# A change to a kernel

A Trainium2 kernel in raw Bass. Each change is traced through the code before it is run; then its result is given, and at the end why.

## The inputs

The reference program's inputs, by name, type and shape:

~~~text
x: float32 [4, 512, 512]
fside_BxS2xS2_0: float32 [4, 512, 512]
ctx_1024: float32 [4, 512, 256]
L0_attn_q_weight: float32 [512, 512]
L0_attn_k_weight: float32 [512, 512]
L0_attn_v_weight: float32 [512, 512]
L0_attn_o_weight: float32 [512, 512]
L0_attn_q_bias: float32 [512]
L0_attn_k_bias: float32 [512]
L0_attn_v_bias: float32 [512]
L0_attn_o_bias: float32 [512]
L0_ffn_router_w: float32 [8, 512]
L0_ffn_w1: float32 [2048, 512]
L0_ffn_b1: float32 [2048]
L0_ffn_w2: float32 [512, 2048]
L0_ffn_b2: float32 [512]
~~~

## The kernel

This version passes the check below. Parts that the changes do not touch are left out, as marked.

~~~python
from contextlib import ExitStack
import concourse.bass as bass
from concourse import mybir
F32, BF16, F16, U32 = mybir.dt.float32, mybir.dt.bfloat16, mybir.dt.float16, mybir.dt.uint32
ALU, ACT, AX = mybir.AluOpType, mybir.ActivationFunctionType, mybir.AxisListType
RMAX = bass.bass_isa.ReduceOp.max
P = 128
B, S, D = 4, 512, 512
T = B * S
NT = T // P
CT = D // P
HEADS, DH = 32, 16
CHUNK = 64
NC = T // CHUNK
GH = 4
NG = HEADS // GH
NI = B * NG
# ... lines 18 to 23 stand in the diff
HALVES = ((0, 0), (0, 1), (1, 0))
E, CAP, FF = 8, 128, 2048
SLOTS = E * CAP
ST = SLOTS // P
FT = FF // P
FFH = D // 2
EPS = 1e-6
Q8 = 127.0
RING = 4
MROW = 48
# ... lines 34 to 36 left out
ROW_UNIT = 2.0 ** 12
QK_TOP = 2.0 ** 12
QK_BOUND = 1400.0 * QMAX
class Own:
    def __init__(self, eng, sem):
        self.eng, self.sem, self.n = eng, sem, 0
    def __call__(self, ins):
        self.n += 1
        ins.then_inc(self.sem, 1)
        self.eng.wait_ge(self.sem, self.n)
def decoder_kernel(nc, x, fside, ctxw, wq, wk, wv, wo, wt, brows, router, w1, b1, w2, b2, out):
    ctx = ExitStack()
    with ctx:
        def sb(name, shape, dt=F32):
            return ctx.enter_context(nc.sbuf_tensor(name, shape, dt))
        def sem(name):
            return ctx.enter_context(nc.semaphore(name))
        def dram(name, shape, dt=F32):
            return nc.dram_tensor(name, shape, dt, kind="Internal").ap()
        slab = [sb(f"slab{i}", [P, 8192]) for i in range(5)]
        WB = sb("WB", [P, 4, CT, D], BF16)
        X = slab[0][:, :].rearrange("p (t d) -> p t d", d=D)
        HT = slab[1][:, :].rearrange("p (b c t) -> p b c t", b=B, c=CT)
        QT = slab[2][:, 0:4096].bitcast(BF16).rearrange("p (b c t) -> p b c t", b=B, c=CT)
        QTF = slab[2][:, 0:4096].bitcast(BF16)
# ... lines 62 to 67 left out
        V = slab[4][:, :].rearrange("p (b g k c) -> p b g k c", b=B, g=NG, k=KB)
# ... lines 69 to 74 left out
        QP = slab[2][:, 4096:6144].bitcast(F16).rearrange("p (r h q) -> p r h q", r=RING, h=2)
        KP = slab[2][:, 6144:8192].bitcast(F16).rearrange("p (r h q) -> p r h q", r=RING, h=2)
        identh = slab[2][:, 0:64].bitcast(F16)
        PROB = slab[3][:, :].rearrange("p (k h q) -> p k h q", k=KB, h=GH)
        CTX = slab[1][:, :].rearrange("p (g q) -> p g q", q=S)
        H2 = slab[1][:, :].rearrange("p (t d) -> p t d", d=D)
        DIN = (D, FFH)
        def tiles(n, lo, width, dt=F32):
            a = slab[n][:, lo:lo + (width * 4 if dt == F32 else width * 2)]
            a = a if dt == F32 else a.bitcast(dt)
            return a.rearrange("p (t d) -> p t d", t=4)
        def turned(n, lo, w):
            return slab[n][:, lo:lo + w * 2].bitcast(BF16).rearrange("p (i t) -> p i t", i=w // P)
        LSTEPS = 2 * B
# ... lines 89 to 126 left out
        EARLY = NI - RING
        ROWS_A = (B - 1) * NG * GH
        WOT = sb("WOT", [P, CT, D])
        HB = sb("HB", [P, 4, D])
        SWV, SWO = sb("SWV", [P, D]), sb("SWO", [P, D])
        identf, ones = sb("identf", [P, P]), sb("ones", [P, P])
        identb = sb("identb", [P, P], BF16)
        LWM = [HB[:, 0], HB[:, 1]]
        CXS = HB[:, 0:2]
        VST = HB[:, 2:4].rearrange("p r (k h c) -> p r k h c", k=KB, h=GH)
        stats = sb("stats", [P, NT, 6])
        mv = sb("mv", [P, NT, 2])
        ve, rstd, half = sb("ve", [P, NT]), sb("rstd", [P, NT]), sb("half", [P, NT])
        sw, swi, wamax = sb("sw", [P, 4, CT]), sb("swi", [P, 4, CT]), sb("wamax", [P, CT])
        brow = sb("brow", [4, D])
        hot = sb("hot", [P, S], BF16)
        PARTS = 3 * NC // B
        COMB, GROUP = HB[0:8, 0, 0:64].bitcast(BF16), HB[0:4, 0, 128:256]
# ... lines 145 to 150 stand in the diff
        MS = SWV[:, 128:144].bitcast(F16)
        MS_PARTS = MS.rearrange("p (a c n) -> p c a n", a=2, c=2)
        MT = SWV[0:32, 0:128].bitcast(F16).rearrange("p (a q) -> p a q", a=2)
        rnd = sb("rnd", [P, 4])
        below = rnd[:, 2:4]
        bound, bounds, qk_scale = sb("bound", [P, 4]), sb("bounds", [P, 4]), sb("qk_scale", [P, 4])
        lr, ls, lsi = sb("lr", [P, CT]), sb("ls", [P, CT]), sb("lsi", [P, CT])
        roots = small["mx"][:, 2 * CT:4 * CT].rearrange("p (a i) -> p a i", a=2)
        lmax = small["mx"][:, 0:2 * CT].rearrange("p (a i) -> p a i", a=2)
        lsc = [small["sc"][:, 2 * CT * c:2 * CT * (c + 1)].rearrange("p (a i) -> p a i", a=2) for c in range(2)]
        lin = [small["inv"][:, 2 * CT * c:2 * CT * (c + 1)].rearrange("p (a i) -> p a i", a=2) for c in range(2)]
# ... lines 162 to 178 left out
        TOP, IDX = route(NT, E), route(NT, E, dt=U32)
# ... lines 180 to 191 left out
        dest, row, tile = (route(NT, dt=U32) for _ in range(3))
# ... lines 193 to 196 left out
        sid, src = route(ST, dt=U32), route(ST, dt=U32)
        RWRAW = route(D)
        LGT = route(S)
        assert at[0] <= 4096
        b1col = sb("b1col", [P, FT])
        fsum = small["cmax"][:, 0:3]
        fsumb = small["cmax"][:, 15:16]
        spare = small["cmax"][:, 16:17]
        ftop = small["cmax"][:, 3:6]
        froot = small["cmax"][:, 6:8]
        fbound = small["cmax"][:, 8:10]
        fw = small["cmax"][:, 10:12]
        fback1, fhid, fback2 = (small["cmax"][:, n:n + 1] for n in (12, 13, 14))
        b2row = WOT[:, 0]
        YR = WOT[:, 1:3]
# ... lines 212 to 218 stand in the diff
        BCN = B * CT * (S // CHUNK)
        def bc(ap):
            return ap.unsqueeze(2).broadcast_to([P, ap.shape[1], CHUNK])
        def by_chain(ap):
            return ap.rearrange("p (a b t) -> p a b t", a=2, b=2)
        def by_chunk(ap):
# ... lines 225 to 231 stand in the diff
        x_in = [sem(f"x_in{b}") for b in range(B)]
        w_in = [sem(f"w_in{m}") for m in range(4)]
        b_in, wt_in, dgi_ready, hot_ready, swi_ready, swi_out = (
            sem(n) for n in ("b_in", "wt_in", "dgi_ready", "hot_ready", "swi_ready", "swi_out"))
        hot_mm, dgo_ready = sem("hot_mm"), sem("dgo_ready")
        dve_own, pool_own = sem("dve_own"), sem("pool_own")
        consts = sem("consts")
        sw_ready, w_scaled, wi_ready, wb_tr, wb_out = (
            sem(n) for n in ("sw_ready", "w_scaled", "wi_ready", "wb_tr", "wb_out"))
        ve_ready, rstd_ready, rows_ready, rows_tr, rows_out = (
# ... lines 242 to 247 stand in the diff
        bound_ready, bounds_ready, scale_ready, kp_ready, identh_ready = (
            sem(n) for n in ("bound_ready", "bounds_ready", "scale_ready", "kp_ready", "identh_ready"))
        split_out = [sem(f"split_out{r}") for r in range(3)]
        v_mm, v_scaled = sem("v_mm"), sem("v_scaled")
        qk_in = [sem(f"qk_in{r}") for r in range(RING)]
        s_ready, s_free, ms_ready, mt_ready, mt_copied = (
            sem(n) for n in ("s_ready", "s_free", "ms_ready", "mt_ready", "mt_copied"))
        mrow_in = [sem("mrow_in0"), sem("mrow_in1")]
        st_ready, probs, vst_ready, pv_done, cx_copied = (
            sem(n) for n in ("st_ready", "probs", "vst_ready", "pv_done", "cx_copied"))
        cx_out = [sem("cx_out0"), sem("cx_out1")]
        den_in = [sem("den_in0"), sem("den_in1")]
        rd_ready, rb_mm = sem("rd_ready"), sem("rb_mm")
        norm_done = sem("norm_done")
        o_mm, o_scaled, x1_done = (sem(n) for n in ("o_mm", "o_scaled", "x1_done"))
        lw_in = [sem(f"lw_in{n}") for n in range(4)]
        l_xabs, l_wabs, l_h2, l_max, l_maxt, l_ratio, l_root, l_roots, l_row, l_xs, l_scale, l_xscaled, l_scaled, l_xq, l_wq, l_qt, l_rowt, l_out = (
            sem("l_" + n) for n in ("xabs", "wabs", "h2", "max", "maxt", "ratio", "root", "roots", "row", "xs", "scale", "xscaled", "scaled", "xq", "wq", "qt",
                                    "rowt", "out"))
        l_wmax, l_mm, l_h, l_silu = sem("l_wmax"), sem("l_mm"), sem("l_h"), sem("l_silu")
        x2_done, x2_out, w1_in, w2_in, b12_in, rw_in = (
            sem(n) for n in ("x2_done", "x2_out", "w1_in", "w2_in", "b12_in", "rw_in"))
        lgt_ready, logit_tr, wt_out, rwt_ready, logit_mm, lg_ready, lg_exp = (
            sem(n) for n in ("lgt_ready", "logit_tr", "wt_out", "rwt_ready", "logit_mm", "lg_ready", "lg_exp"))
        oh_ready, cum_ready, any_ready, rank_ready, place_ready, slot_mm, same_ready, tot_mm, tot_ready = (
            sem(n) for n in ("oh_ready", "cum_ready", "any_ready", "rank_ready", "place_ready", "slot_mm", "same_ready",
                             "tot_mm", "tot_ready"))
        sid_ready = sem("sid_ready")
        xg_in = [sem(f"xg_in{t}") for t in range(ST)]
        sq_ready, b1_ready, f_mm, f_sum, f_top, f_scales, wt_lo, x_lo, gelu_done, hid_lo = (
            sem(n) for n in ("sq_ready", "b1_ready", "f_mm", "f_sum", "f_top", "f_scales", "wt_lo", "x_lo", "gelu_done", "hid_lo"))
        f1_mm, gelu_out, f2_mm, y_ready, y_out = (sem(n) for n in ("f1_mm", "gelu_out", "f2_mm", "y_ready", "y_out"))
        def steps(eng, body):
            for i in range(RING):
                body(i, i)
            with eng.Fori(1, NI // RING - 1) as n:
                for r in range(RING):
                    body(n * RING + r, r)
            for i in range(NI - RING, NI):
                body(i, i % RING)
# ... lines 288 to 291 left out
        SBANKS = (0, 2)
# ... lines 293 to 307 left out
        def pairs(i, lo=0, hi=8):
            for n in range(lo, hi):
# ... lines 310 to 317 left out
        def _(sp):
# ... lines 319 to 329 left out
            sp.dma_start(brow[:, :], brows).then_inc(b_in, 16)
            for m in (2, 3):
                sp.wait_ge(wi_ready, m - 1)
# ... lines 333 to 341 left out
            def store_split(u):
                sp.wait_ge(qk_l, u + 1)
                half, m, o = u // 8, u % 2, u % 8 // 2
                for slot, part in enumerate((Q_PARTS, K_PARTS)[m]):
                    sp.dma_start(QKS[m][slot].rearrange("(b g) x h q -> (g x h) b q", b=B)[P * o:P * o + P, 2 * half:2 * half + 2],
                                 SPLIT[:, u % 3, part].rearrange("p (b q) -> p b q", b=2)).then_inc(split_out[u % 3], 16)
            for u in range(NT):
                store_split(u)
                if u == 4:
                    sp.wait_ge(kp_ready, 1)
# ... lines 352 to 366 left out
            def send_context(i, r):
                sp.wait_ge(cx_copied, i + 1)
                g = (i - r % 2) // 2 if isinstance(i, int) else (i - r % 2) * S
                for h in range(GH):
                    p0 = 64 * (r % 2) + DH * h
                    dst = CTX[p0:p0 + DH, g] if isinstance(i, int) else slab[1][p0:p0 + DH, bass.ds((i - r % 2) * (S // 2), S)]
                    sp.dma_start(dst, CXS[32 * h:32 * h + DH, r % 2]).then_inc(cx_out[r % 2], 16)
                sp.dma_start(DEN[bass.ds(i * GH, GH)], CXS[DH:P:32, r % 2]).then_inc(cx_out[r % 2], 16)
            def body(i, r):
                if exists(i + 3):
                    wait(sp, st_ready, 16 * i)
                    load_qk(i + 3, (r + 3) % RING)
                if exists(i + 1):
                    send_maxima(i + 1, r + 1)
                if not (isinstance(i, int) and i == 0):
                    send_context(i - 1, (r - 1) % RING)
# ... lines 383 to 386 left out
            send_context(NI - 1, RING - 1)
# ... lines 388 to 399 left out
            sp.dma_start(b2row, b2.unsqueeze(0).broadcast_to([P, D])).then_inc(b12_in, 16)
# ... lines 401 to 405 left out
            sp.wait_ge(logit_mm, B)
# ... lines 407 to 409 left out
        def _(pool):
# ... lines 411 to 415 left out
            nc.gpsimd.memset(ones[:, :], 1.0).then_inc(consts, 1)
            own(nc.gpsimd.memset(rnd[:, 0:1], ROUND))
            nc.gpsimd.memset(rnd[:, 1:2], -ROUND).then_inc(consts, 1)
            def diagonal(dst, scale, signal):
                nc.gpsimd.tensor_tensor(dst.rearrange("p (o q) -> p o q", q=P),
                                        identf[:, :].unsqueeze(1).broadcast_to([P, CT, P]),
                                        scale.unsqueeze(2).broadcast_to([P, CT, P]), ALU.mult).then_inc(signal, 1)
# ... lines 423 to 430 left out
            def inv_std(lo, hi, k):
                pool.wait_ge(ve_ready, k)
                r, v, h = (by_chain(a[:, :])[:, :, lo:hi] for a in (rstd, ve, half))
                nc.gpsimd.tensor_tensor(r, v, h, ALU.pow).then_inc(rstd_ready, 1)
            def quantise(k):
                pool.wait_ge(tm_ready, k)
                nc.gpsimd.partition_all_reduce(tmaxb[:, :], tm[:, :], P, RMAX).then_inc(tmax_ready, 1)
            pool.wait_ge(consts, 3)
            weight_diagonals(0)
            weight_diagonals(1)
            inv_std(0, 2, 1)
            pool.wait_ge(bound_ready, 1)
            nc.gpsimd.partition_all_reduce(bounds[:, :], bound[:, :], P, RMAX).then_inc(bounds_ready, 1)
# ... lines 444 to 452 stand in the diff
                wait(pool, pv_done, KB * (i - 1))
                src = slab[4][:, bass.ds(i * (KB * 64), KB * 64)].rearrange("p (k h j) -> p k h j", k=KB, h=GH)
                for k in range(KB):
                    ins = nc.gpsimd.tensor_copy(VST[:, r % 2, k, :, 0:DH], src[:, k])
                ins.then_inc(vst_ready, 1)
                if isinstance(i, int) and i in (EARLY, EARLY + 1):
                    n = 64 * (i - EARLY)
                    nc.gpsimd.tensor_copy(SPREAD.rearrange("p (r j) -> p r j", j=DH)[:, n:n + 64],
                                          identf[:, n:n + 64].unsqueeze(2).broadcast_to([P, 64, DH])).then_inc(consts, 1)
            steps(pool, body)
            pool.wait_ge(rb_mm, B * CT)
# ... lines 464 to 494 left out
            own(nc.gpsimd.iota(LGT[:, 0:P].bitcast(U32), pattern=[[1, P]], base=0, channel_multiplier=0))
            own(nc.gpsimd.tensor_copy(iotap, LGT[:, 0:P].bitcast(U32)))
# ... lines 497 to 500 left out
            for h in range(2):
                own(nc.gpsimd.tensor_copy(later[:, h].rearrange("p (t e) -> p t e", e=E),
                                          same.unsqueeze(1).broadcast_to([P, 2 * NT, E])))
# ... lines 504 to 514 left out
            pool.wait_ge(x2_out, 16 * B)
# ... lines 516 to 526 left out
        def _(dve):
# ... lines 528 to 530 left out
            def weight(m):
                dve.wait_ge(w_in[m], 16)
                own(nc.vector.tensor_reduce(wamax[:, :], WR[:, m % 2], AX.X, ALU.max, apply_absolute_value=True))
                own(nc.vector.tensor_scalar(sw[:, m], wamax[:, :], 1.0 / QMAX, 1e-9, ALU.mult, ALU.max))
                nc.vector.reciprocal(swi[:, m], sw[:, m]).then_inc(sw_ready, 1)
            def statistics(lo, hi):
                for t in range(lo, hi):
                    ins = nc.vector.bn_stats(stats[:, t], X[:, t])
                own(ins)
            def moments(lo, hi):
                for t in range(NT):
                    if lo <= t // KB % 2 < hi:
                        ins = nc.vector.bn_aggr(mv[:, t], stats[:, t])
                own(ins)
                nc.vector.tensor_scalar(by_chain(ve[:, :])[:, :, lo:hi], by_chain(mv[:, :, 1])[:, :, lo:hi], LN_EPS, None,
                                        ALU.add).then_inc(ve_ready, 1)
            def moments_of(b):
# ... lines 548 to 550 left out
                nc.vector.tensor_scalar(ve[:, KB * b:KB * b + KB], mv[:, KB * b:KB * b + KB, 1], LN_EPS, None,
                                        ALU.add).then_inc(ve_ready, 1)
            def normal_rows(k, tiles, first=0):
                for n, t in enumerate(tiles, first):
                    if n >= 4:
                        dve.wait_ge(rows_tr, NT * (k - 1) + n - 3)
                    nc.vector.tensor_scalar(HB[:, n % 4], X[:, t], mv[:, t, 0:1], rstd[:, t:t + 1],
                                            ALU.subtract, ALU.mult).then_inc(rows_ready, 1)
            def extremes(b):
                lo, hi = b * BCN // B, (b + 1) * BCN // B
                _, v = quantised(lo, hi)
                nc.vector.tensor_reduce(small["mx"][:, lo:hi], v, AX.X, ALU.max)
                own(nc.vector.tensor_reduce(small["mn"][:, lo:hi], v, AX.X, ALU.min))
            def bound_of_scores():
# ... lines 565 to 567 left out
                own(nc.vector.tensor_reduce(qk_scale[0:4, 0:1], brow[:, :], AX.X, ALU.max, apply_absolute_value=True))
                nc.vector.tensor_scalar(bound[0:4, 2:4], identf[0:4, 0:2], qk_scale[0:4, 0:1], None,
                                        ALU.mult).then_inc(bound_ready, 1)
            def scales_of_scores():
                dve.wait_ge(bounds_ready, 1)
                own(nc.vector.scalar_tensor_tensor(bounds[:, 0:2], bounds[:, 0:2], QK_BOUND, bounds[:, 2:4], ALU.mult, ALU.add))
                nc.vector.scalar_tensor_tensor(qk_scale[:, 2:3], bounds[:, 0:1], QK_TOP ** -2.0, bounds[:, 1:2], ALU.mult,
                                               ALU.mult).then_inc(scale_ready, 1)
                own(nc.vector.reciprocal(bounds[:, 2:4], bounds[:, 0:2]))
                own(nc.vector.tensor_scalar(qk_scale[:, 0:2], bounds[:, 2:4], QK_TOP, None, ALU.mult))
            def chunk_bias_parts(k, ps, scale, part, first=0):
                y = CBY[:, first:first + part.shape[1]]
                dve.wait_ge(cb_ready, k)
                own(nc.vector.tensor_tensor(y, ps, scale, ALU.mult))
                for g in range(2):
                    own(nc.vector.tensor_copy(part, y))
                    ins = nc.vector.scalar_tensor_tensor(part if g else y, part, below[:, g:g + 1], y, ALU.mult, ALU.add)
                    if g == 0:
                        own(ins)
                ins.then_inc(cbp_ready, 1)
# ... lines 588 to 593 stand in the diff
                own(nc.vector.tensor_tensor(flat["mn"], flat["cbias"], flat["mn"], ALU.subtract))
                own(nc.vector.tensor_tensor(flat["cmax"], flat["mx"], flat["mn"], ALU.max))
# ... lines 596 to 623 stand in the diff
                                            s0i[:, :].rearrange("p (b n) -> p b n", b=B).unsqueeze(1).broadcast_to(
                                                [P, CT, B, NC // B]), ALU.mult))
                nc.vector.tensor_copy(CBX[k - 1].rearrange("p c (b g n) -> p (c b) g n", b=B, g=4),
# ... lines 627 to 652 stand in the diff
            dve.wait_ge(hot_mm, 2)
            nc.vector.tensor_copy(hot[:, :], PS[:, 7, :]).then_inc(hot_ready, 1)
            nc.vector.tensor_copy(below[:, :], PS[:, 6, 0:2]).then_inc(hot_ready, 1)
            for b in range(B):
                dve.wait_ge(x_in[b], 16)
                statistics(KB * b, KB * b + KB)
                if b < 2:
# ... lines 660 to 668 stand in the diff
                extremes(b)
            def bias_parts():
                dve.wait_ge(swi_out, 3)
                chunk_bias_parts(1, PS[:, 5:7], SWI[:, 0:2], CBP[:, 0:2])
                chunk_bias_parts(1, PS[:, 7:8], SWI[:, 2:3], CBP[:, 2:3], 2)
            quantise(1, bias_parts)
            for m in range(2):
                ins = nc.vector.tensor_tensor(AQ[:, m], s0[:, :].unsqueeze(1).broadcast_to([P, CT, NC]),
                                              sw[:, m].unsqueeze(2).broadcast_to([P, CT, NC]), ALU.mult)
# ... lines 678 to 681 left out
            def rest(u):
                dve.wait_ge(qk_h, u + 1)
                nc.vector.tensor_tensor(SPLIT[:, u % 3, 1], XF[u % 3], SPLIT[:, u % 3, 0], ALU.subtract).then_inc(qk_l, 1)
            for u in range(NT):
# ... lines 686 to 689 left out
                ps = PS[:, qk_banks(u):qk_banks(u) + 2].rearrange("p a (n k) -> p (a n) k", k=CHUNK)
                nc.vector.tensor_tensor(by_chunk(XF[u % 3]), ps, bc(AQ[:, m, o, 16 * half:16 * half + 16]),
# ... lines 692 to 701 left out
            def maxima(i, r):
                for j, ahead, x, n in pairs(i):
                    ring, bank = (r + ahead) % RING, SBANKS[x % 2]
                    dve.wait_ge(s_ready, 8 * j + x + 1)
                    nc.vector.tensor_reduce(NM[:, ring].rearrange("p (a x) -> p a x", a=2)[:, :, x], PS[:, bank:bank + 2, :], AX.X,
                                            ALU.max, negate=True).then_inc(s_free, 1)
                    if x == 7:
# ... lines 709 to 711 left out
                        nc.vector.tensor_scalar(MS_PARTS[:, 0], nm, 1.0 / ROW_UNIT, None, ALU.mult).then_inc(ms_ready, 1)
                        dve.wait_ge(ms_ready, 2 * j + 1)
                        nc.vector.scalar_tensor_tensor(MS_PARTS[:, 1], nm, 1.0 / ROW_UNIT, MS_PARTS[:, 0], ALU.mult,
                                                       ALU.subtract).then_inc(ms_ready, 1)
                    if n == TURN_STEP and exists(i + 1):
                        turned_maxima(i + 1, (r + 1) % RING)
                if isinstance(i, int) and i == NI - 2:
                    turned_maxima(i + 1, (r + 1) % RING)
# ... lines 720 to 726 left out
            for n in range(B * CT):
                if n == 0:
                    dve.wait_ge(den_in[0], 16)
                    nc.vector.reciprocal(RECIP[0:ROWS_A], DENS[0:ROWS_A]).then_inc(rd_ready, 1)
                if n == 2 * CT:
                    dve.wait_ge(den_in[1], 16)
                    nc.vector.reciprocal(RECIP[ROWS_A:P], DENS[ROWS_A:P]).then_inc(rd_ready, 1)
# ... lines 734 to 738 left out
            def bias_parts():
                dve.wait_ge(swi_out, 4)
                chunk_bias_parts(2, PS[:, 7:8], SWIO.unsqueeze(1), CBPO.unsqueeze(1))
            quantise(2, bias_parts)
            def residual(t):
                dve.wait_ge(o_scaled, t + 1)
                nc.vector.tensor_tensor(X[:, t], X[:, t], HB[:, t % 4], ALU.add).then_inc(x1_done, 1)
# ... lines 746 to 764 left out
            def largest_of_tiles(dst, a, signal):
                own(nc.vector.tensor_tensor(a[:, 0:2], a[:, 0:2], a[:, 2:4], ALU.max))
                nc.vector.tensor_tensor(dst, a[:, 0], a[:, 1], ALU.max).then_inc(signal, 1)
# ... lines 768 to 787 left out
            def both_roots(n):
# ... lines 789 to 791 left out
                nc.vector.reciprocal(roots[:, 0, 0:ic], roots[:, 1, 0:ic]).then_inc(l_roots, 1)
# ... lines 793 to 798 left out
            def steps_of_rounding(n):
# ... lines 800 to 804 left out
                nc.vector.reciprocal(lin[c], lsc[c]).then_inc(l_scale, 1)
# ... lines 806 to 859 left out
            nc.vector.tensor_reduce(same, identf[:, :].rearrange("p (k e) -> p e k", e=E), AX.X, ALU.add).then_inc(same_ready, 1)
# ... lines 861 to 892 left out
            nc.vector.tensor_tensor(LG, LG, mxl.unsqueeze(2).broadcast_to([P, NT, E]), ALU.subtract).then_inc(lg_ready, 1)
# ... lines 894 to 942 left out
            nc.vector.tensor_scalar(src, SMETA[:, :, 0], -1.0, 0.0, ALU.add, ALU.max).then_inc(sid_ready, 1)
            own(nc.vector.tensor_reduce(SMETA[:, :, 1:4], slot[:, :, 2:RECORD].rearrange("p t (g k) -> p t g k", k=3), AX.X, ALU.add))
            own(nc.vector.tensor_scalar(cnt[:, 0:ST], SMETA[:, :, 0], 0.0, float(T + 1), ALU.is_equal, ALU.mult))
            nc.vector.scalar_tensor_tensor(sid, SMETA[:, :, 0], -1.0, cnt[:, 0:ST], ALU.add, ALU.add).then_inc(sid_ready, 1)
# ... lines 947 to 957 left out
            def low(k):
                raw, hi, lo = piece(k)
                dve.wait_ge(wt_out, k + 1)
                nc.vector.scalar_tensor_tensor(lo, raw, fw[:, k // 4:k // 4 + 1], hi, ALU.mult, ALU.subtract).then_inc(wt_lo, 1)
            low(0)
            low(1)
            def low_rows(t):
                dve.wait_ge(rows_out, 2 * NT + t + 1)
                nc.vector.tensor_tensor(XGT[:, 1, :, P * t:P * t + P], PS[:, 6 + t % 2].rearrange("p (c q) -> p c q", c=CT),
                                        XGT[:, 0, :, P * t:P * t + P], ALU.subtract).then_inc(x_lo, 1)
            for t in range(ST):
                dve.wait_ge(xg_in[t], 16)
                dve.wait_ge(rows_tr, 2 * NT + t - 3)
                nc.vector.tensor_scalar(HB[:, t % 4], XG[:, t], SMETA[:, t, 2:3], SMETA[:, t, 3:4],
                                        ALU.subtract, ALU.mult).then_inc(rows_ready, 1)
# ... lines 973 to 982 left out
            own(nc.vector.reciprocal(fback2, froot[:, 1:2]))
# ... lines 984 to 986 left out
            for n in range(2 * FT):
                h, j = n // FT, n % FT
                dve.wait_ge(gelu_out, n + 1)
                nc.vector.scalar_tensor_tensor(HID[h][:, 1, j], HB[:, n % 4], fhid, HID[h][:, 0, j], ALU.mult,
                                               ALU.subtract).then_inc(hid_lo, 1)
                if n in (6, 8, 10, 12):
                    low(n // 2 + 1)
            for t in range(ST):
                dve.wait_ge(f2_mm, t + 1)
                own(nc.vector.scalar_tensor_tensor(YR[:, t % 2], PS[:, 4 + t % 2], fback2, b2row, ALU.mult, ALU.add))
                nc.vector.scalar_tensor_tensor(XG[:, t], YR[:, t % 2], SMETA[:, t, 1:2], XG[:, t], ALU.mult,
                                               ALU.add).then_inc(y_ready, 1)
        @block.tensor
        def _(pe):
            pe.wait_ge(consts, 2)
            pe.wait_ge(dve_own, 1)
            def weight(m):
                pe.wait_ge(wi_ready, m + 1)
                pe.wait_ge(wb_out, m)
                for o in range(CT):
                    for i in range(CT):
                        ins = nc.tensor.transpose(WTRB[:, i, P * o:P * o + P], WI[:, m % 2, o, P * i:P * i + P], identb[:, :])
                ins.then_inc(wb_tr, 1)
            pe.wait_ge(consts, 4)
            pe.wait_ge(dve_own, 3)
            nc.tensor.matmul(PS[:, 7, :].rearrange("p (j c) -> p j c", c=CHUNK),
                             COMB,
                             identb[0:8, 0:8].unsqueeze(2).broadcast_to([8, 8, CHUNK]), start=True,
# ... lines 1015 to 1029 left out
            weight(0)
            weight(1)
# ... lines 1032 to 1034 left out
            weight(2)
            weight(3)
            pe.wait_ge(wb_out, 4)
            for m in range(3):
                pe.wait_ge(dgi_ready, m + 1)
                nc.tensor.matmul(PS[:, m, :], ones[:, :], DGI[:, m], start=True, stop=True).then_inc(swi_ready, 1)
            pe.wait_ge(dg_ready, 2)
            for n in range(2):
                nc.tensor.matmul(PS[:, 4 + n, :], ones[:, :], DGS[:, n], start=True, stop=True).then_inc(swrow_ready, 1)
            def chunk_bias(k, first, banks):
                pe.wait_ge(cbt_ready, k)
                for n, bank in enumerate(banks):
                    m = first + n
# ... lines 1048 to 1054 stand in the diff
            pe.wait_ge(b_in, 16)
            pe.wait_ge(swi_out, 3)
            chunk_bias(1, 0, (5, 6, 7))
            pe.wait_ge(hot_ready, 2)
            pe.wait_ge(q_dve, 1)
            for u in range(NT):
                half, m, o = u // 8, u % 2, u % 8 // 2
                if u == 8:
                    pe.wait_ge(q_dve, 2)
                    pe.wait_ge(q_act, 1)
# ... lines 1065 to 1089 left out
            def scores(i, r, lo, hi):
                for j, ahead, x, n in pairs(i, lo, hi):
                    ring, bank = (r + ahead) % RING, SBANKS[x % 2]
                    if x == 0:
                        pe.wait_ge(qk_in[ring], j * (64 // RING) + (64 - 64 // RING * ring))
                    wait(pe, s_free, 8 * j + x - 1)
                    p, t = x // 4, x % 4
                    for a in range(2):
                        rows = slice(LOW * a, LOW * a + MROW)
                        ins = nc.tensor.matmul(PS[:, bank + a, :], QP[rows, ring, p, P * t:P * t + P], KP[rows, ring, p, :],
# ... lines 1100 to 1115 left out
            def context(i, r, k, half):
# ... lines 1117 to 1121 left out
                cols = slice(S // 2 * half, S // 2 * half + S // 2)
# ... lines 1123 to 1171 left out
            pe.wait_ge(norm_done, B * CT)
            pe.wait_ge(dgo_ready, 1)
            pe.wait_ge(cx_copied, NI)
            nc.tensor.matmul(PS[:, 6, :], ones[:, :], DGO, start=True, stop=True).then_inc(swi_ready, 1)
            chunk_bias(2, 3, (7,))
            pe.wait_ge(q_dve, 3)
            for t in range(NT):
                if t == 8:
                    pe.wait_ge(q_dve, 4)
# ... lines 1181 to 1250 left out
            pe.wait_ge(l_h, 8 * B)
# ... lines 1252 to 1265 left out
            pe.wait_ge(lgt_ready, B)
# ... lines 1267 to 1271 left out
            nc.tensor.matmul(PS[:, 1, 1:2], ones[:, :], fsum[:, 1:2], start=True, stop=True)
            nc.tensor.matmul(PS[:, 1, 0:1], ones[:, :], fsum[:, 0:1], start=True, stop=False)
            nc.tensor.matmul(PS[:, 1, 0:1], ones[:, :], fsumb, start=False, stop=True).then_inc(f_mm, 1)
# ... lines 1275 to 1281 left out
            for h in range(2):
                ins = nc.tensor.matmul(PS[:, 5, 0:2 * NT * E], totals[:, h:h + 1].broadcast_to([P, P]), later[:, h], start=False,
# ... lines 1284 to 1289 left out
            nc.tensor.matmul(PS[:, 7, 0:NT], rank_totals[0:NT, 0:1].broadcast_to([NT, P]), strict[0:NT], start=False,
# ... lines 1291 to 1298 left out
            nc.tensor.matmul(PS[:, 4, 0:1], ones[:, :], fsum[:, 2:3], start=True, stop=True).then_inc(f_mm, 1)
            norm(3, ST // 2)
            pe.wait_ge(x_lo, ST // 2)
            for n in range(2 * FT):
# ... lines 1303 to 1311 left out
                for i in range(CT):
                    for a, b in HALVES:
                        ins = nc.tensor.matmul(PS[:, n % 4], W1T[:, a, i, P * j:P * j + P], XGT[:, b, i, S * h:S * h + S],
# ... lines 1315 to 1328 left out
        def _(act):
            def weight(m):
                act.wait_ge(wb_tr, m + 1)
                nc.scalar.activation(WB[:, m], WTRB, ACT.Copy).then_inc(wb_out, 1)
            def turned_rows(n, dst, bank):
                act.wait_ge(rows_tr, n + 1)
                nc.scalar.activation(dst, PS[:, bank].rearrange("p (c q) -> p c q", c=CT), ACT.Copy).then_inc(rows_out, 1)
# ... lines 1336 to 1338 left out
            def round_weight(m):
                act.wait_ge(sw_ready, m + 1)
                if m:
                    act.wait_ge(wi_ready, m)
                for o in range(CT):
                    nc.scalar.activation(WTMP[:, o], WR[:, m % 2, o], ACT.Identity, bias=rnd[:, 0:1],
                                         scale=swi[:, m, o:o + 1]).then_inc(w_scaled, 1)
                act.wait_ge(w_scaled, CT * (m + 1))
                if m >= 2:
                    act.wait_ge(wb_tr, m - 1)
                nc.scalar.activation(WI[:, m % 2], WTMP[:, :, :], ACT.Identity, bias=rnd[:, 1:2]).then_inc(wi_ready, 1)
# ... lines 1350 to 1357 stand in the diff
                                             scale=scale[:, q:q + 1] if scale else 1.0).then_inc(q_step, 1)
                    count_q[0] += hi - lo
                    act.wait_ge(q_step, count_q[0])
                nc.scalar.activation(a, a, ACT.Identity, bias=rnd[:, 1:2]).then_inc(q_step, 1)
                count_q[0] += 1
                act.wait_ge(q_step, count_q[0])
                for q in range(lo, hi):
                    part, _ = quantised(q, q + 1)
                    ins = nc.scalar.activation(QTF[:, CHUNK * q:CHUNK * q + CHUNK], part, ACT.Copy,
                                               scale=small["pws"][:, q:q + 1])
# ... lines 1368 to 1372 left out
            weight(0)
            weight(1)
            norm(1, range(NT))
            round_weight(2)
            round_weight(3)
            weight(2)
            weight(3)
            act.wait_ge(swi_ready, 3)
            nc.scalar.activation(SWI, PS[:, 0:3], ACT.Copy).then_inc(swi_out, 1)
            for n, row in enumerate((SWV, SWO)):
# ... lines 1383 to 1388 stand in the diff
                    act.wait_ge(split_out[u % 3], 48 * (u // 3))
                nc.scalar.activation(SPLIT[:, u % 3, 0], XF[u % 3], ACT.Copy).then_inc(qk_h, 1)
            act.wait_ge(scale_ready, 1)
            score_scale = act.alloc_register("score_scale")
            act.load(score_scale, qk_scale[0:1, 2:3].bitcast(mybir.dt.int32))
            act.wait_ge(qk_l, NT)
            for r in range(3):
                act.wait_ge(split_out[r], 48 * len(range(r, NT, 3)))
            def copy_context(i, r):
                act.wait_ge(pv_done, KB * i + KB)
                wait(act, cx_out[r % 2], 40 * (i - r % 2))
                nc.scalar.activation(CXS[:, r % 2], PS[:, 6, :], ACT.Copy).then_inc(cx_copied, 1)
            def body(i, r):
                for t in range(16):
# ... lines 1403 to 1406 left out
                    nc.scalar.activation(PROB[:, k, 2 * a + p], PS[:, st_bank(t), :], ACT.Exp,
                                         scale=score_scale).then_inc(probs, 1)
                    if t == 7 and not (isinstance(i, int) and i == 0):
                        copy_context(i - 1, (r - 1) % RING)
            steps(act, body)
            copy_context(NI - 1, RING - 1)
            act.wait_ge(swi_ready, 4)
            nc.scalar.activation(SWIO, PS[:, 6, :], ACT.Copy).then_inc(swi_out, 1)
# ... lines 1415 to 1433 left out
            for n in range(LSTEPS):
# ... lines 1435 to 1442 left out
                for t in range(4):
                    nc.scalar.activation(LW[c][a][:, t], LW[c][a][:, t], ACT.Identity, bias=rnd[:, 0:1],
                                         scale=lin[c][:, 1, t:t + 1]).then_inc(l_scaled, 1)
                act.wait_ge(l_scaled, 4 * n + 4)
                nc.scalar.activation(LWQ[c][a], LW[c][a], ACT.Identity, bias=rnd[:, 1:2]).then_inc(l_wq, 1)
                act.wait_ge(l_rowt, n + 1)
                nc.scalar.activation(ROWW[c], PS[:, 4 * c], ACT.Copy).then_inc(l_out, 1)
                xi = xin(n)
                for t in range(4):
                    nc.scalar.activation(xi[:, t], xi[:, t], ACT.Identity, bias=rnd[:, 0:1],
                                         scale=lin[c][:, 0, t:t + 1]).then_inc(l_xscaled, 1)
                act.wait_ge(l_xscaled, 4 * n + 4)
                nc.scalar.activation(LXQ[c][a], xi, ACT.Identity, bias=rnd[:, 1:2]).then_inc(l_xq, 1)
                for k, dst in ((1, LWT), (0, LXT)):
                    ps = PS[:, 4 * c + 2 * (1 - k):4 * c + 2 * (1 - k) + 2].rearrange("p a b -> p (a b)").bitcast(BF16)
                    act.wait_ge(l_qt, 2 * n + 2 - k)
                    nc.scalar.activation(dst[c][a], ps[:, 0:4 * width(n)].rearrange("p (i t) -> p i t", t=S),
                                         ACT.Copy).then_inc(l_out, 1)
            nc.scalar.activation(spare, rnd[:, 0:1], ACT.Exp, scale=0.0).then_inc(lg_exp, 1)
# ... lines 1462 to 1470 left out
            for k in range(4):
                nc.scalar.activation(W1T[:, 0, :, D * k:D * k + D], WRAW1[:, :, D * k:D * k + D], ACT.Copy,
                                     scale=fw[:, 0:1]).then_inc(wt_out, 1)
            act.wait_ge(x2_done, B)
# ... lines 1475 to 1478 left out
            act.wait_ge(x2_out, 16 * B)
# ... lines 1480 to 1482 left out
            for n in range(2 * FT):
# ... lines 1484 to 1490 left out
                nc.scalar.activation(HB[:, n % 4], PS[:, n % 4], ACT.Gelu, bias=b1col[:, j:j + 1],
                                     scale=fback1).then_inc(gelu_done, 1)
                act.wait_ge(gelu_done, n + 1)
                nc.scalar.activation(HID[h][:, 0, j], HB[:, n % 4], ACT.Copy, scale=fhid).then_inc(gelu_out, 1)
                if n in (1, 3, 5, 7):
                    k = n // 2
                    act.wait_ge(f_scales, 3)
                    nc.scalar.activation(W2T[:, 0, 4 * k:4 * k + 4], WRAW2[:, 4 * k:4 * k + 4], ACT.Copy,
                                         scale=fw[:, 1:2]).then_inc(wt_out, 1)
# ... lines 1500 to 1527 left out
~~~

## The check

Each version is built for the chip and then run in the instruction-level simulator with its race detector on. The run must end, and the outputs must be finite and agree with the reference within bounds. A version can fail by a data race, a semaphore race, a deadlock, NaN or inf, wrong values, a read of memory that it has not written, or a refusal by the build. The simulator fills memory that was never written with NaN and refuses most reads of bytes that still belong to an earlier tile. The race detector takes semaphore waits and drains, with what follows from them, as order. Queue order serves between TensorE's matmuls and transposes, except in the row-tile case below; on another engine it does not order a compute instruction's write after an earlier compute instruction's read, whatever the distance. It also counts as data races, when nothing orders them, two engines on one PSUM bank and 32-partition quadrant, reads included; two matmuls from different row tiles of one tiling mode into one bank and quadrant; and two Pool instructions in which different Q7 cores both read or both write the same 16 partitions, the cores being counted from each operand's start partition. A wait on an engine's compute instruction covers its earlier compute instructions. Most reads of SBUF or PSUM bytes last written under another tensor's name are refused, padding included.

## Change 1, to the kernel above

~~~diff
--- before.py
+++ after.py
@@ -18,6 +18,7 @@
 KB = S // P
 QMAX = 7.0
 ROUND = 12582912.0
+MANTISSA, EXPONENT = 0x7FFFFF, 2.0 ** 23
 LN_EPS = 1e-5
 W_TOP, H_TOP = 2.0 ** 14, 2.0 ** 15
 X_NORM = 23.0
@@ -145,6 +146,7 @@
         small = {n: sb(n, [P, CT * NC]) for n in ("mx", "mn", "cbias", "cmax", "ind", "pw", "inv", "pws", "sc")}
         tm, tmaxb, s0, s0i = sb("tm", [P, NC]), sb("tmaxb", [P, NC]), sb("s0", [P, NC]), sb("s0i", [P, NC])
         s0col = sb("s0col", [P, NT])
+        top_bits = sb("top_bits", [P, NC], U32)
         AQ = sb("AQ", [P, 2, CT, NC])
         CBY = HB[:, 0:3]
         NM = SWV[:, 144:144 + 16 * RING].rearrange("p (r n) -> p r n", r=RING)
@@ -212,7 +214,7 @@
         PS = ctx.enter_context(nc.psum_tensor("PS", [P, 8, 512], F32))
         WTRB = PS[:, 4:6, :].rearrange("p a b -> p (a b)").bitcast(BF16).rearrange("p (i o) -> p i o", i=CT)
         QKS = [dram(f"{n}_split", [3, NI, 2 * DH, 2, S], F16) for n in "qk"]
-        pick = [small[n][0:4, :] for n in ("mx", "cmax", "pw")]
+        PICKS = [[slab[4][0:4, lo + P * n:lo + P * n + P] for n in range(3)] for lo in (6144, 5888)]
         CBX = [t.rearrange("p (c r) -> p c r", c=CT) for t in (slab[3][:, 7680:8192], slab[4][:, 5376:5888])]
         CBT = small["mn"][:, :].rearrange("p (c n) -> p c n", c=CT)
         DEN = dram("denominators", [NI * GH, S])
@@ -225,7 +227,8 @@
             return ap.rearrange("p (n k) -> p n k", k=CHUNK)
         def over_channels(ap):
             return ap[:, :].rearrange("p (b c n) -> p c b n", b=B, c=CT)
-        Q_HALF, Q_DVE, Q_ACT = 64, 100, 28
+        Q_HALF, Q_DVE, Q_ACT = 64, 92, 36
+        PASSES = ("bias", "scale", "round", "back")
         def quantised(lo, hi):
             a = slab[1][:, CHUNK * lo:CHUNK * hi]
             return a, by_chunk(a)
@@ -242,6 +245,7 @@
             sem(n) for n in ("ve_ready", "rstd_ready", "rows_ready", "rows_tr", "rows_out"))
         tm_ready, tmax_ready, qs_ready, q_dve, q_act, q_step = (
             sem(n) for n in ("tm_ready", "tmax_ready", "qs_ready", "q_dve", "q_act", "q_step"))
+        qb_ready = sem("qb_ready")
         cbt_ready, dg_ready, swrow_ready, cb_ready, cbp_ready, ab_ready = (
             sem(n) for n in ("cbt_ready", "dg_ready", "swrow_ready", "cb_ready", "cbp_ready", "ab_ready"))
         qk_mm, qk_scaled, qk_h, qk_l = (sem(n) for n in ("qk_mm", "qk_scaled", "qk_h", "qk_l"))
@@ -444,9 +448,6 @@
             weight_diagonals(2)
             weight_diagonals(3)
             quantise(1)
-            pool.wait_ge(swi_ready, 3)
-            pool.wait_ge(swrow_ready, 2)
-            nc.gpsimd.memset(KP[:, :, :, :], ROW_UNIT).then_inc(kp_ready, 1)
             pool.wait_ge(v_scaled, NT)
             own(nc.gpsimd.memset(VST[:, :, :, :, DH:32], 1.0))
             def body(i, r):
@@ -588,6 +589,12 @@
             def quantise(k, bias_parts):
                 s = small
                 flat = {n: s[n][:, :] for n in s}
+                def each_tile(ap):
+                    return ap[:, :].rearrange("p (b n) -> p b n", b=B).unsqueeze(2).broadcast_to([P, B, CT, NC // B])
+                def four(ap):
+                    return ap[:, :].rearrange("p (b c n) -> p b c n", b=B, c=CT)
+                def bits(name):
+                    return s[name][:, :].bitcast(U32)
                 own(nc.vector.tensor_tensor(flat["sc"], flat["mx"], flat["mn"], ALU.add))
                 own(nc.vector.tensor_scalar(flat["cbias"], flat["sc"], 0.5, None, ALU.mult))
                 own(nc.vector.tensor_tensor(flat["mx"], flat["mx"], flat["cbias"], ALU.subtract))
@@ -596,28 +603,15 @@
                 nc.vector.tensor_reduce(tm[:, :].rearrange("p (b n) -> p b n", b=B),
                                         s["cmax"][:, :].rearrange("p (b c n) -> p b n c", b=B, c=CT), AX.X,
                                         ALU.max).then_inc(tm_ready, 1)
-                own(nc.vector.memset(flat["pw"], 2.0 ** -7))
+                nc.vector.tensor_scalar(flat["ind"], flat["cbias"], -1.0, None, ALU.mult).then_inc(qb_ready, 1)
+                own(nc.vector.tensor_scalar(bits("pw"), bits("cmax"), 23, None, ALU.logical_shift_right))
+                own(nc.vector.tensor_scalar(bits("mx"), bits("cmax"), MANTISSA, None, ALU.bitwise_and))
                 if k == 1:
                     scales_of_scores()
                 dve.wait_ge(tmax_ready, k)
-                def each_tile(ap):
-                    return ap[:, :].rearrange("p (b n) -> p b n", b=B).unsqueeze(2).broadcast_to([P, B, CT, NC // B])
-                def four(ap):
-                    return ap[:, :].rearrange("p (b c n) -> p b c n", b=B, c=CT)
-                own(nc.vector.tensor_copy(four(s["mx"]), each_tile(tmaxb)))
-                def passes(j, dst):
-                    return nc.vector.scalar_tensor_tensor(flat[dst], flat["cmax"], 2.0 ** (7 - j), flat["mx"],
-                                                          ALU.mult, ALU.is_gt)
-                own(passes(0, "ind"))
-                for j in range(7):
-                    now, other = ("ind", "sc")[j % 2], ("sc", "ind")[j % 2]
-                    if j < 6:
-                        passes(j + 1, other)
-                    own(nc.vector.scalar_tensor_tensor(flat["pw"], flat[now], 1.0, flat["pw"], ALU.add, ALU.mult))
+                if k == 1:
+                    dve.wait_ge(wi_ready, 4)
                 own(nc.vector.tensor_scalar(s0[:, :], tmaxb[:, :], 1.0 / QMAX, None, ALU.mult))
-                own(nc.vector.tensor_tensor(four(s["sc"]), four(s["pw"]), each_tile(s0), ALU.mult))
-                own(nc.vector.tensor_scalar(flat["sc"], flat["sc"], 1e-9, None, ALU.max))
-                own(nc.vector.reciprocal(flat["inv"], flat["sc"]))
                 own(nc.vector.tensor_scalar(s0[:, :], s0[:, :], 1e-9, None, ALU.max))
                 own(nc.vector.reciprocal(s0i[:, :], s0[:, :]))
                 own(nc.vector.tensor_tensor(flat["mn"].rearrange("p (c b n) -> p c b n", b=B, c=CT), over_channels(s["cbias"]),
@@ -627,26 +621,43 @@
                                       flat["mn"].rearrange("p (c n) -> p c n", n=NC // B).unsqueeze(2).broadcast_to(
                                           [P, CT * B, 4, NC // B]))
                 for n, m in enumerate(((0, 1, 2), (3,))[k - 1]):
-                    ins = nc.vector.tensor_scalar(pick[n].rearrange("p (b g n) -> p b g n", b=B, g=4),
+                    ins = nc.vector.tensor_scalar(PICKS[k - 1][n].rearrange("p (b g n) -> p b g n", b=B, g=4),
                                                   s0i[0:4, :].rearrange("p (b n) -> p b n", b=B).unsqueeze(2).broadcast_to(
                                                       [4, B, 4, NC // B]), identf[0:4, m:m + 1], None, ALU.mult)
                 ins.then_inc(cbt_ready, 1)
-                own(nc.vector.tensor_scalar(flat["ind"], flat["cbias"], -1.0, None, ALU.mult))
+                own(nc.vector.tensor_scalar(tm[:, :].bitcast(U32), tmaxb[:, :].bitcast(U32), 23, None, ALU.logical_shift_right))
+                own(nc.vector.tensor_scalar(top_bits[:, :], tmaxb[:, :].bitcast(U32), MANTISSA, None, ALU.bitwise_and))
+                own(nc.vector.tensor_tensor(four(s["inv"]), four(s["pw"]).bitcast(U32), each_tile(tm).bitcast(U32), ALU.subtract))
+                own(nc.vector.tensor_tensor(four(s["sc"]), four(s["mx"]).bitcast(U32), each_tile(top_bits), ALU.is_gt))
+                own(nc.vector.tensor_tensor(flat["sc"], flat["sc"], flat["inv"], ALU.add))
+                own(nc.vector.tensor_scalar(flat["sc"], flat["sc"], -7.0, EXPONENT, ALU.max, ALU.mult))
+                own(nc.vector.tensor_scalar(bits("inv"), flat["sc"], 127.0 * EXPONENT, None, ALU.add))
+                own(nc.vector.tensor_scalar(tm[:, :], tmaxb[:, :], 1.0 / QMAX, None, ALU.mult))
+                own(nc.vector.tensor_tensor(four(s["sc"]), four(s["inv"]), each_tile(tm), ALU.mult))
+                own(nc.vector.tensor_scalar(flat["sc"], flat["sc"], 1e-9, None, ALU.max))
+                own(nc.vector.reciprocal(flat["inv"], flat["sc"]))
                 nc.vector.tensor_tensor(four(s["pws"]), four(s["sc"]), each_tile(s0i), ALU.mult).then_inc(qs_ready, 1)
                 dve.wait_ge(qs_ready, k)
-                for lo, hi in ((0, Q_HALF), (Q_HALF, Q_DVE)):
+                def one_pass(kind, lo, hi):
                     part, v = quantised(lo, hi)
-                    own(nc.vector.tensor_tensor(v, v, bc(s["cbias"][:, lo:hi]), ALU.subtract))
-                    own(nc.vector.tensor_tensor(v, v, bc(s["inv"][:, lo:hi]), ALU.mult))
-                    own(nc.vector.tensor_scalar(part, part, ROUND, ROUND, ALU.add, ALU.subtract))
-                    nc.vector.tensor_tensor(by_chunk(QTF[:, CHUNK * lo:CHUNK * hi]), v, bc(s["pws"][:, lo:hi]),
-                                            ALU.mult).then_inc(q_dve, 1)
-                    if lo == 0:
-                        bias_parts()
+                    if kind == "bias":
+                        own(nc.vector.tensor_tensor(v, v, bc(s["cbias"][:, lo:hi]), ALU.subtract))
+                    if kind == "scale":
+                        own(nc.vector.tensor_tensor(v, v, bc(s["inv"][:, lo:hi]), ALU.mult))
+                    if kind == "round":
+                        own(nc.vector.tensor_scalar(part, part, ROUND, ROUND, ALU.add, ALU.subtract))
+                    if kind == "back":
+                        nc.vector.tensor_tensor(by_chunk(QTF[:, CHUNK * lo:CHUNK * hi]), v, bc(s["pws"][:, lo:hi]),
+                                                ALU.mult).then_inc(q_dve, 1)
+                for kind in PASSES:
+                    one_pass(kind, 0, Q_HALF)
+                bias_parts()
                 for u in range(2):
                     ins = nc.vector.tensor_copy(s0col[64 * u:64 * u + 64, :],
                                                 s0[64 * u:64 * u + 64, :].rearrange("p (t u) -> p u t", u=2)[:, u])
                     own(ins)
+                for kind in PASSES:
+                    one_pass(kind, Q_HALF, Q_DVE)
             own(nc.vector.tensor_copy(COMB.rearrange("p (t j) -> p t j", j=8), identb[0:8, 0:8].unsqueeze(1).broadcast_to([8, 16, 8])))
             own(nc.vector.tensor_copy(GROUP.rearrange("p (b g j) -> p b g j", b=4, g=4),
                                       identf[0:4, 0:4].unsqueeze(1).unsqueeze(3).broadcast_to([4, 4, 4, 8])))
@@ -660,9 +671,9 @@
                     weight(b)
             bound_of_scores()
             moments(0, 2)
+            weight(2)
             dve.wait_ge(rstd_ready, 1)
             normal_rows(1, range(NT))
-            weight(2)
             weight(3)
             for b in range(B):
                 dve.wait_ge(rows_out, KB * (b + 1))
@@ -1048,7 +1059,7 @@
                     for i in range(CT):
                         nc.tensor.matmul(PS[:, bank, :], CBX[k - 1][:, i], WT3[:, m, i] if m < 3 else WOT[:, i],
                                          start=i == 0, stop=False)
-                    ins = nc.tensor.matmul(PS[:, bank, :], pick[n], brow[:, :], start=False, stop=True)
+                    ins = nc.tensor.matmul(PS[:, bank, :], PICKS[k - 1][n], brow[:, :], start=False, stop=True)
                 ins.then_inc(cb_ready, 1)
             pe.wait_ge(swi_out, 1)
             pe.wait_ge(wt_in, 64)
@@ -1350,8 +1361,10 @@
             def quantise(k):
                 lo, hi = Q_DVE, Q_DVE + Q_ACT
                 a, _ = quantised(lo, hi)
-                act.wait_ge(qs_ready, k)
+                act.wait_ge(qb_ready, k)
                 for bias, scale in ((small["ind"], None), (None, small["inv"])):
+                    if scale:
+                        act.wait_ge(qs_ready, k)
                     for q in range(lo, hi):
                         part, _ = quantised(q, q + 1)
                         nc.scalar.activation(part, part, ACT.Identity, bias=bias[:, q:q + 1] if bias else rnd[:, 0:1],
@@ -1383,6 +1396,8 @@
                 act.wait_ge(swrow_ready, n + 1)
                 nc.scalar.activation(row[:, :], PS[:, 4 + n], ACT.Copy).then_inc(swi_out, 1)
             quantise(1)
+            nc.scalar.activation(KP.rearrange("p r h q -> p (r h q)"), ones[:, 0:1].broadcast_to([P, RING * 2 * S]), ACT.Copy,
+                                 scale=ROW_UNIT).then_inc(kp_ready, 1)
             for u in range(NT):
                 act.wait_ge(qk_scaled, u + 1)
                 if u >= 3:
~~~

### Trace

1. The diff, hunk by hunk.
 - Constants `MANTISSA` and `EXPONENT` are added.
 - `top_bits`, [P, 32] U32, is allocated (128 bytes per partition).
 - `pick` (in `small` mx, cmax, pw) becomes `PICKS`, at slab[4] columns 6144 to 6528 for k=1 and from 5888 for k=2.
 - The DVE/ACT split goes from 100/28 to 92/36, and `PASSES` is added.
 - Semaphore `qb_ready` is added.
 - Pool loses the KP memset and its waits on `swi_ready` 3 and `swrow_ready` 2.
 - DVE `quantise` finds powers of two from exponent bits. `ind` moves up with `qb_ready`, a `wi_ready` 4 wait is added, and `s0col` moves.
 - `weight(2)` moves before the `rstd_ready` wait.
 - PE reads `PICKS`.
 - ACT starts its bias pass on `qb_ready`.
 - ACT writes KP.

2. Does the space still fit? Printed allocations in bytes: slabs 163840, WB 16384, WOT 8192, HB 8192, SWV and SWO 4096, identf and ones 1024, identb 256, stats 384, mv 128. Then ve/rstd/half 192, sw/swi/wamax 144, brow 2048, hot 1024, small 9*512 = 4608, tm to s0i 512, s0col 64, top_bits 128, AQ 1024. Last, rnd and the three bounds 64, lr/ls/lsi 48, b1col 64. The total is 212416, against about 212,800. Rounding the small tensors up to 32 bytes adds 128. About 300 bytes remain. Some declarations are left out, so the exact total cannot be formed, but the printed lines fit.

3. Moved `weight(2)`: could DVE block on `w_in[2]` for ever? SP loads m=2 after `sp.wait_ge(wi_ready, m - 1)`, that is `wi_ready` 1. ACT gives that in `round_weight(0)`, which needs `sw_ready` 1. DVE's `weight(0)` ran in the b loop. Nothing in that printed chain needs `normal_rows`. `moments` has already signalled `ve_ready`, so Pool is not held either. The printed chain has no cycle.

4. New wait `dve.wait_ge(wi_ready, 4)`: ACT's `round_weight(3)` needs `sw_ready` 4 (DVE `weight(3)`, issued earlier) and `wb_tr` 2. PE's first two transposes need `wi_ready` 1 and 2 and `wb_out` 1. ACT's preceding `norm(1)` needs rows, and those precede `quantise` on DVE. PE's `chunk_bias(1)`, which waits on `cbt_ready`, comes after all four PE weights. No cycle.

5. `qb_ready`: `ind` is written from `cbias`, which is under `own`. ACT then adds `ind` in place to chunks 92 to 127 of slab[1]. Could DVE still be reading them? The last reads are the `extremes` reductions. The min is under `own`, and a wait on an engine's compute instruction covers its earlier compute ones. DVE later touches only 0 to 64 and 64 to 92. The counts are 1 and 2 for k=1 and 2, and each ACT wait uses k. At k=2 the rewrite of `ind` follows ACT's later `qk_h` increments, which DVE waited for in `rest`. Ordered.

6. ACT's scale pass reads `inv` after `qs_ready` k. `inv` temporarily holds the exponent difference and then the power bits. Is a half-made value visible? In `quantise` the only ACT reader is behind `if scale: act.wait_ge(qs_ready, k)`, and the final reciprocal is under `own` before that increment. Each `q_step` wait follows `count_q`, which adds `hi - lo` = 36, so no constant 28 is left over. PE's `q_dve` waits of 1 to 4 still match two "back" passes per call, and `q_act` covers the rest of the second half.

7. The arithmetic. Old: `pw` = 2^-7 doubled for each j in 0..6 with cmax*2^(7-j) > top. That is the least e >= -7 with cmax <= top*2^e. New: e = Ec - Et + (mc > mt), clamped at -7.
 - Ratio 1: 0 + 0 = 0, old result 2^0.
 - cmax = 1.5, top = 4: 127 - 129 + (0.5 > 0) = -1, and 1.5 <= 2 holds while 1.5 <= 1 does not.
 - cmax = 0: the clamp gives -7.
 
 Since cmax <= top, e <= 0. The two agree.

8. Are the bit operations exact? Shift and AND run on U32 views in and out, and the Trainium skill's page on DVE scalar operands says logical operations are exact on the raw 32-bit lane and immediates are raw. Subtract and `is_gt` see integers below 2^23 that convert exactly to fp32; the output of each is an F32 view, so a negative difference survives. `max(-7)` then times 2^23 is exact. Adding 127*2^23 gives (127+e)*2^23, at most 1065353216, a multiple of 2^23 and so exact in fp32 although above 2^24, and it converts to U32 without loss. Read as F32 it is 2^e. Then `tm` = tmaxb/QMAX unclamped, times the power, then max 1e-9, in the old order. Operand shapes [P,4,4,8] with one broadcast are the shapes of the removed multiply by `each_tile(s0)`, so the pattern rank does not grow.

9. Hazards among the DVE steps. `tm` was read by Pool, and `dve.wait_ge(tmax_ready, k)` precedes its rewrite. `mx` is overwritten with mantissas after `own` on the cmax computation. `pw`, `inv`, `sc` and `top_bits` each pass through `own` between write and read. The CBX copy reads `mn`, which is not rewritten afterwards in the call. In `chunk_bias` PE no longer reads mx, cmax or pw, so their reuse after `cbt_ready` is harmless.

10. `PICKS[0]`, 4 partitions, 6144 to 6528. DVE writes all 4*4*8 = 128 columns of each n, and PE reads after `cbt_ready` 1. Who used those bytes before? The layouts of WR, WTMP, WI and WT3 are left out. The added wait covers ACT's reads of WR and WTMP, since `wi_ready` 4 is the fourth rounding. It would not cover PE's transposes of WI for weights 2 and 3. The printed lines show no WI there, so no race follows. Later V writes to slab[4] come after matmuls that follow `chunk_bias(1)` on PE.

11. `PICKS[1]`: only n=0, 5888 to 6016, is used. It is V of step 23, and the neighbouring `CBX[1]` at 5376 to 5888 is V of steps 21 and 22, written in the same DVE stretch. PE reads after `cbt_ready` 2. Whether a left-out name occupies 5888 is not shown.

12. KP on ACT. The output is 4*2*512 = 4096 fp16 elements and the source is `ones[:, 0:1]` broadcast to 4096. 4096.0 is exact in fp16. The removed Pool waits protected PE's reads of the diagonals. ACT has already waited for `swi_ready` 3 and, in `for n, row in enumerate((SWV, SWO))`, for `swrow_ready` 1 and 2. Is `ones` written? Those matmuls read it after its memset, so the order follows through them. SP's `kp_ready` 1 comes after `store_split(4)`. ACT signals before its u loop, so there is no cycle, and the later loads remain behind the fill.

13. `s0col` now precedes the second DVE half. Its input `s0` is final by then, and its consumers come after `quantise`. `bias_parts` keeps its place after the first half, with `swi_out` 3 given before ACT's `quantise(1)`. At k=2, `swi_out` 4 does not depend on the new steps.

14. Weighing: no fault follows from a printed line. The riskiest new access is the `PICKS[0]` write into slab[4], closed as far as printed by `dve.wait_ge(wi_ready, 4)`. Behind it come the unseen occupant of 5888 at k=2 and the thin space margin. The forecast is a pass.

Verdict before the run: it passes the check (chance of passing: 79 in 100).

### Result

The version passed the check. It also gave the right result on a Trainium2 chip.

## Why change 1 passed

A near version produced NaN or inf:

~~~text
NonfiniteError: inv has 128 nan elements, 0.78125%
~~~

From that version to this one:

~~~diff
--- before.py
+++ after.py
@@ -215,5 +215,5 @@
         WTRB = PS[:, 4:6, :].rearrange("p a b -> p (a b)").bitcast(BF16).rearrange("p (i o) -> p i o", i=CT)
         QKS = [dram(f"{n}_split", [3, NI, 2 * DH, 2, S], F16) for n in "qk"]
-        pick = [small[n][0:4, :] for n in ("mx", "cmax", "pw")]
+        PICKS = [[slab[4][0:4, lo + P * n:lo + P * n + P] for n in range(3)] for lo in (6144, 5888)]
         CBX = [t.rearrange("p (c r) -> p c r", c=CT) for t in (slab[3][:, 7680:8192], slab[4][:, 5376:5888])]
         CBT = small["mn"][:, :].rearrange("p (c n) -> p c n", c=CT)
@@ -610,4 +610,6 @@
                     scales_of_scores()
                 dve.wait_ge(tmax_ready, k)
+                if k == 1:
+                    dve.wait_ge(wi_ready, 4)
                 own(nc.vector.tensor_scalar(s0[:, :], tmaxb[:, :], 1.0 / QMAX, None, ALU.mult))
                 own(nc.vector.tensor_scalar(s0[:, :], s0[:, :], 1e-9, None, ALU.max))
@@ -620,5 +622,5 @@
                                           [P, CT * B, 4, NC // B]))
                 for n, m in enumerate(((0, 1, 2), (3,))[k - 1]):
-                    ins = nc.vector.tensor_scalar(pick[n].rearrange("p (b g n) -> p b g n", b=B, g=4),
+                    ins = nc.vector.tensor_scalar(PICKS[k - 1][n].rearrange("p (b g n) -> p b g n", b=B, g=4),
                                                   s0i[0:4, :].rearrange("p (b n) -> p b n", b=B).unsqueeze(2).broadcast_to(
                                                       [4, B, 4, NC // B]), identf[0:4, m:m + 1], None, ALU.mult)
@@ -1058,5 +1060,5 @@
                         nc.tensor.matmul(PS[:, bank, :], CBX[k - 1][:, i], WT3[:, m, i] if m < 3 else WOT[:, i],
                                          start=i == 0, stop=False)
-                    ins = nc.tensor.matmul(PS[:, bank, :], pick[n], brow[:, :], start=False, stop=True)
+                    ins = nc.tensor.matmul(PS[:, bank, :], PICKS[k - 1][n], brow[:, :], start=False, stop=True)
                 ins.then_inc(cb_ready, 1)
             pe.wait_ge(swi_out, 1)
~~~

The weak place is the new life of `pw` and `mx` in `quantise`. They now receive exponents and mantissas before the pick rows are written, and DVE reads them after: `four(s["pw"]).bitcast(U32)` feeds the subtraction and `four(s["mx"]).bitcast(U32)` the comparison. The old `pick` lay in partitions 0 to 3 of `mx`, `cmax` and `pw`. The line that keeps the values intact is `PICKS = [[slab[4][0:4, ...`.

The near version kept `pick` there. At k=1, n=2, m=2, `identf[0:4, m:m + 1]` puts fp32 `s0i` into partition 2 of `pw` and zeros in its other three rows. Read as U32, those floats are huge integers instead of exponents. After `EXPONENT` the value is far above the U32 range, and a saturated all-ones word read as F32 is NaN (likely). One row of 128 columns is 128 of 16384 elements, the printed 0.78125%. The zero rows clamp to -7 and stay finite. The rule comes from the code: a scratch view must not overlay a value still to be read.

The kernel before the change was safe because its last reads of `mx` and `pw` preceded the pick writes. The move to slab[4] brings `dve.wait_ge(wi_ready, 4)`, likely for weight scratch there; leaving out that wait alone was not run.

The trace in hindsight. Steps 7 and 8 (the power-of-two arithmetic) and 10 (the `PICKS` write) carried the forecast. Step 9 came nearest to the real risk but for `mx` and `pw` tested only `own` ordering and PE's reads. It did not ask whether the pick rows fall between DVE's write and read of `pw` and `mx`, the fault the near version shows, so the main reason for `PICKS` went unstated. The result settles the open space total of step 2 and, for the checked run, the occupants of slab[4] at 6144 and 5888. Steps 2, 3, 10 and 11 rested partly on left-out lines.

To carry over. When a change makes a buffer carry a value further down a routine, list every alias of that buffer and check that none is written between the new write and the new read, even on one engine in perfect order.
